# A change to a kernel

A Trainium2 kernel in Tile for eight cores. Each change is traced through the code before it is run; then its result is given, and at the end why.

## The inputs

From the reference program:

~~~python
kernel_name = 'mk_recurrent_d2_jaxref_r8_695a0a'
~~~

The reference program's inputs, by name, type and shape, before any split over the cores:

~~~text
L0_attn_x: bfloat16 [8, 512, 128]
L0_attn_Wq: bfloat16 [128, 128]
L0_attn_Wk: bfloat16 [128, 128]
L0_attn_Wv: bfloat16 [128, 128]
L0_attn_Wo: bfloat16 [128, 128]
L0_attn_bo: bfloat16 [128]
L0_attn_gamma: bfloat16 [128]
L0_attn_beta: bfloat16 [128]
L0_ffn_router_w: bfloat16 [8, 128]
L0_ffn_w1: bfloat16 [8, 512, 128]
L0_ffn_b1: bfloat16 [8, 512]
L0_ffn_w2: bfloat16 [8, 128, 512]
L0_ffn_b2: bfloat16 [8, 128]
L1_attn_Wqkv: bfloat16 [384, 128]
L1_attn_bqkv: bfloat16 [384]
L1_attn_Wd: bfloat16 [128, 128]
L1_attn_bd: bfloat16 [128]
L1_ffn_w_g: bfloat16 [128, 8]
L1_ffn_c_fc: bfloat16 [8, 128, 512]
L1_ffn_c_proj: bfloat16 [8, 512, 128]
~~~

## The kernel

This version passes the check below.

~~~python
import numpy as np
import concourse.bass as bass
import concourse.tile as tile
from concourse import mybir
from concourse.kernels.custom_comms.mesh import tile_mesh_allgather_device
f32 = mybir.dt.float32
f16 = mybir.dt.float16
b16 = mybir.dt.bfloat16
AF = mybir.ActivationFunctionType
ALU = mybir.AluOpType
AX = mybir.AxisListType
GROUPS = [list(range(8))]
CAP = 1280.0
BIG = -1.0e30
def input_shard_spec():
    return {"L0_attn_x": (("core_a", "core_b", "hbm"), None, None)}
def _consts(nc):
    import ml_dtypes
    p = np.arange(128)
    ident = np.eye(128, dtype=np.float32)
    mu = np.where(p[None, :] > p[:, None], BIG, 0.0).astype(np.float32)
    ms = np.where(p[None, :] <= p[:, None], BIG, 0.0).astype(np.float32)
    tri = (p[:, None] < p[None, :]).astype(np.float32)
    q = np.arange(32)
    mrep = np.tile(np.where(q[None, :] >= q[:, None], BIG, 0.0).astype(np.float32), (4, 16))
    irep = np.tile(np.eye(32, dtype=np.float32), (4, 16))
    ang = np.arange(512, dtype=np.float64).reshape(4, 128).T
    cs = np.stack([np.cos(ang), np.sin(ang)], 1).astype(np.float32).reshape(128, 8)
    rank = np.zeros((8, 128, 8), np.float32)
    for c in range(8):
        rank[c, :, :c] = 1.0
    b32 = np.concatenate([ident, cs], 1)
    bb = np.concatenate([ident, mu, ms, tri, mrep], 1).astype(ml_dtypes.bfloat16)
    bh = np.concatenate([ident, irep], 1).astype(np.float16)
    return (
        nc.inline_tensor(np.ascontiguousarray(b32), name="kc_b32"),
        nc.inline_tensor(np.ascontiguousarray(bb), name="kc_bb"),
        nc.inline_tensor(np.ascontiguousarray(bh), name="kc_bh"),
        nc.inline_tensor(rank, name="kc_rank"),
    )
def kernel(tc: tile.TileContext, ins: dict, outs: list) -> None:
    nc = tc.nc
    out = outs[0]
    pid = nc.sync.partition_id()
    b32_d, bb_d, bh_d, rank_d = _consts(nc)
    import contextlib
    with contextlib.ExitStack() as st:
        st.enter_context(nc.allow_low_precision(reason="fp16 and bf16 operands are chosen per stage"))
        cp = st.enter_context(tc.tile_pool(name="const", bufs=1))
        wp = st.enter_context(tc.tile_pool(name="work", bufs=2))
        ps = st.enter_context(tc.psum_pool(name="ps", bufs=2))
        def psum(tag, shape, dt=f32, bufs=2):
            return ps.tile(shape, dt, tag=tag, name=tag, bufs={"a": 3, "s2": 2, "c": 1}[tag])
        xb = cp.tile([128, 4, 128], b16, name="xb")
        nc.sync.dma_start(out=xb[:], in_=ins["L0_attn_x"][0].rearrange("(t p) d -> p t d", p=128))
        b32t = cp.tile([128, 136], f32, name="b32t")
        nc.scalar.dma_start(out=b32t[:], in_=b32_d[:, :])
        bbt = cp.tile([128, 1024], b16, name="bbt")
        nc.gpsimd.dma_start(out=bbt[:], in_=bb_d[:, :])
        bht = cp.tile([128, 640], f16, name="bht")
        nc.gpsimd.dma_start(out=bht[:], in_=bh_d[:, :])
        id32 = b32t[:, 0:128]
        cosT = b32t[:, 128:132]
        sinT = b32t[:, 132:136]
        idb, mub, msb, trib = (bbt[:, 128 * i:128 * i + 128] for i in range(4))
        mrep = bbt[:, 512:1024]
        idh = bht[:, 0:128]
        irep = bht[:, 128:640]
        wA = cp.tile([128, 4, 128], b16, name="wA")
        for i, k in enumerate(("Wq", "Wv", "Wk", "Wo")):
            nc.sync.dma_start(out=wA[:, i], in_=ins["L0_attn_" + k][:, :])
        rw = cp.tile([8, 2, 128], b16, name="rw")
        nc.scalar.dma_start(out=rw[:, 0], in_=ins["L0_ffn_router_w"][:, :])
        nc.scalar.dma_start(out=rw[:, 1], in_=ins["L0_ffn_b2"][:, :])
        b1s = cp.tile([8, 512], b16, name="b1s")
        nc.scalar.dma_start(out=b1s[:], in_=ins["L0_ffn_b1"][:, :])
        w1s = cp.tile([128, 8, 4, 128], b16, tag="S1", name="w1s")
        w2s = cp.tile([128, 8, 512], b16, tag="G1", name="w2s")
        for e in range(0, 8, 2):
            nc.sync.dma_start(out=w1s[:, e:e + 2], in_=ins["L0_ffn_w1"][e:e + 2].rearrange("e (p c) d -> p e c d", c=4))
            nc.scalar.dma_start(out=w2s[:, e:e + 2], in_=ins["L0_ffn_w2"][e:e + 2].rearrange("e d h -> d e h"))
        vec = cp.tile([128, 4, 128], b16, name="vec")
        for i, k in enumerate(("L0_attn_bo", "L0_attn_gamma", "L0_attn_beta", "L1_attn_bd")):
            nc.gpsimd.dma_start(out=vec[:, i], in_=ins[k][:].partition_broadcast(128))
        bqkv = cp.tile([128, 384], b16, name="bqkv")
        nc.gpsimd.dma_start(out=bqkv[:], in_=ins["L1_attn_bqkv"][:].partition_broadcast(128))
        wqs = cp.tile([128, 4, 128], b16, name="wqs")
        nc.sync.dma_start(out=wqs[:, 0:3], in_=ins["L1_attn_Wqkv"].rearrange("(r p) d -> p r d", p=128))
        nc.sync.dma_start(out=wqs[:, 3], in_=ins["L1_attn_Wd"][:, :])
        wg = cp.tile([128, 8], b16, name="wg")
        nc.gpsimd.dma_start(out=wg[:], in_=ins["L1_ffn_w_g"][:, :])
        cfc = cp.tile([128, 8, 512], b16, name="cfc")
        cpj = cp.tile([128, 8, 4, 128], b16, name="cpj")
        for e in range(0, 8, 4):
            nc.sync.dma_start(out=cfc[:, e:e + 4], in_=ins["L1_ffn_c_fc"][e:e + 4].rearrange("e d h -> d e h"))
            nc.scalar.dma_start(out=cpj[:, e:e + 4], in_=ins["L1_ffn_c_proj"][e:e + 4].rearrange("e (p c) d -> p e c d", c=4))
        rmask = cp.tile([128, 8], f32, name="rmask")
        nc.sync.dma_start(out=rmask[:], in_=rank_d[bass.ds(pid, 1), :, :].rearrange("a p e -> (a p) e"))
        oneb = cp.tile([128, 128], b16, name="oneb")
        nc.gpsimd.memset(oneb[:], 1.0)
        oneh = cp.tile([128, 2], f16, name="oneh")
        nc.gpsimd.memset(oneh[:], 1.0)
        mhalf = cp.tile([128, 4], f32, name="mhalf")
        nc.gpsimd.memset(mhalf[:], -0.5)
        w32 = cp.tile([128, 4, 128], f32, name="w32")
        nc.vector.tensor_copy(w32[:], wA[:])
        rw32 = cp.tile([8, 2, 128], f32, name="rw32")
        nc.gpsimd.tensor_copy(rw32[:], rw[:])
        vec32 = cp.tile([128, 4, 128], f32, name="vec32")
        nc.gpsimd.tensor_copy(vec32[:], vec[:])
        bqkv32 = cp.tile([128, 384], f32, name="bqkv32")
        nc.gpsimd.tensor_copy(bqkv32[:], bqkv[:])
        wg32 = cp.tile([128, 8], f32, name="wg32")
        nc.gpsimd.tensor_copy(wg32[:], wg[:])
        qaug = cp.tile([128, 4, 16, 32], f16, name="qaug")
        kaug = cp.tile([128, 4, 16, 32], f16, name="kaug")
        nc.gpsimd.memset(qaug[:], 0.0)
        nc.gpsimd.memset(kaug[:], 0.0)
        nc.gpsimd.memset(kaug[:, :, :, 8:9], 1.0)
        BD = [cp.tile([128, 16, 128], f16, name="BD%d" % g) for g in range(4)]
        for g in range(4):
            nc.gpsimd.memset(BD[g][:], 0.0)
        def layernorm(src, dst):
            stt = wp.tile([128, 4, 6], f32, tag="ln_st", name="ln_st")
            mv = wp.tile([128, 4, 2], f32, tag="ln_mv", name="ln_mv")
            rs = wp.tile([128, 4], f32, tag="ln_rs", name="ln_rs")
            for t in range(4):
                nc.vector.bn_stats(stt[:, t], src[:, t])
                nc.vector.bn_aggr(mv[:, t], stt[:, t])
            nc.vector.tensor_scalar(rs[:], mv[:, :, 1], 1e-5, None, op0=ALU.add)
            rs2 = wp.tile([128, 4], f32, tag="ln_rs2", name="ln_rs2")
            nc.gpsimd.tensor_tensor(rs2[:], rs[:], mhalf[:], op=ALU.pow)
            for t in range(4):
                nc.vector.tensor_scalar(dst[:, t], src[:, t], mv[:, t, 0:1], rs2[:, t:t + 1], op0=ALU.subtract, op1=ALU.mult)
        def transpose4(src, n=4):
            p = psum("a", [128, 4, 128])
            for t in range(n):
                nc.tensor.transpose(p[:, t], src[:, t], id32)
            return p
        x0 = cp.tile([128, 4, 128], f32, name="x0")
        nc.vector.tensor_copy(x0[:], xb[:])
        xn = cp.tile([128, 4, 128], f32, name="xn")
        layernorm(x0, xn)
        pT = transpose4(xn)
        xT32 = cp.tile([128, 512], f32, name="xT32")
        xT16 = cp.tile([128, 512], f16, name="xT16")
        nc.vector.tensor_copy(xT32[:], pT[:].rearrange("p t k -> p (t k)"))
        nc.scalar.copy(xT16[:], pT[:].rearrange("p t k -> p (t k)"))
        eq = cp.tile([128, 4, 128], f32, name="eq")
        vv = cp.tile([128, 4, 128], f32, name="vv")
        nmq = cp.tile([128, 4], f32, name="nmq")
        zq = cp.tile([128, 4], f32, name="zq")
        for tt in range(2):
            p = psum("a", [128, 2, 256])
            for u in range(2):
                t = 2 * tt + u
                nc.tensor.matmul(p[:, u], lhsT=xT32[:, 128 * t:128 * t + 128], rhs=w32[:, 0:2].rearrange("p a b -> p (a b)"), start=True, stop=True)
            nc.vector.tensor_reduce(nmq[:, 2 * tt:2 * tt + 2], p[:, :, 0:128], axis=AX.X, op=ALU.max, negate=True)
            for u in range(2):
                t = 2 * tt + u
                nc.scalar.activation(eq[:, t], p[:, u, 0:128], AF.Exp, bias=nmq[:, t:t + 1], accum_out=zq[:, t:t + 1])
            nc.vector.tensor_copy(vv[:, 2 * tt:2 * tt + 2], p[:, :, 128:256])
        pk = psum("a", [128, 512])
        nc.tensor.matmul(pk[:], lhsT=w32[:, 2], rhs=xT32[:], start=True, stop=True)
        nmk = cp.tile([128, 1], f32, name="nmk")
        zk = cp.tile([128, 1], f32, name="zk")
        nc.vector.tensor_reduce(nmk[:], pk[:], axis=AX.X, op=ALU.max, negate=True)
        ekT = cp.tile([128, 4, 128], f32, name="ekT")
        nc.scalar.activation(ekT[:].rearrange("p t k -> p (t k)"), pk[:], AF.Exp, bias=nmk[:], accum_out=zk[:])
        p = transpose4(ekT)
        ek = cp.tile([128, 4, 128], f32, name="ek")
        nc.vector.tensor_copy(ek[:], p[:])
        p = transpose4(eq)
        eqT = cp.tile([128, 4, 128], f32, name="eqT")
        nc.scalar.copy(eqT[:], p[:])
        pc = psum("a", [128, 128])
        for t in range(4):
            nc.tensor.matmul(pc[:], lhsT=vv[:, t], rhs=ek[:, t], start=t == 0, stop=t == 3)
        ctT = cp.tile([128, 128], f32, name="ctT")
        nc.vector.tensor_copy(ctT[:], pc[:])
        rk = cp.tile([128, 1], f32, name="rk")
        nc.vector.reciprocal(rk[:], zk[:])
        rq = cp.tile([128, 4], f32, name="rq")
        nc.vector.reciprocal(rq[:], zq[:])
        pw = psum("a", [128, 128])
        nc.tensor.matmul(pw[:], lhsT=ctT[:], rhs=w32[:, 3], start=True, stop=True)
        cw0 = cp.tile([128, 128], f32, name="cw0")
        nc.vector.tensor_scalar(cw0[:], pw[:], rk[:], 128.0 ** -0.5, op0=ALU.mult, op1=ALU.mult)
        xnb = cp.tile([128, 4, 128], f32, name="xnb")
        nc.gpsimd.tensor_tensor(xnb[:], xn[:], vec32[:, 0:1].to_broadcast([128, 4, 128]), op=ALU.add)
        po = psum("a", [128, 4, 128])
        s0 = cp.tile([128, 4, 128], f32, name="s0")
        for t in range(4):
            nc.tensor.matmul(po[:, t], lhsT=eqT[:, t], rhs=cw0[:], start=True, stop=True)
        for t in range(4):
            nc.vector.scalar_tensor_tensor(s0[:, t], po[:, t], rq[:, t:t + 1], xnb[:, t], op0=ALU.mult, op1=ALU.add)
        layernorm(s0, s0)
        nc.gpsimd.tensor_tensor(s0[:], s0[:], vec32[:, 1:2].to_broadcast([128, 4, 128]), op=ALU.mult)
        nc.gpsimd.tensor_tensor(s0[:], s0[:], vec32[:, 2:3].to_broadcast([128, 4, 128]), op=ALU.add)
        def router(xT, wr, nm):
            pr = psum("a", [128, 4, 8])
            for t in range(4):
                nc.tensor.matmul(pr[:, t], lhsT=xT[:, 128 * t:128 * t + 128], rhs=wr, start=True, stop=True)
            lg = cp.tile([128, 4, 8], f32, name=nm + "lg")
            nc.vector.tensor_copy(lg[:], pr[:])
            top = cp.tile([128, 4, 8], f32, name=nm + "top")
            for t in range(4):
                nc.vector.max(out=top[:, t], in_=lg[:, t])
            oh = cp.tile([128, 4, 16], f32, name=nm + "oh")
            sel = cp.tile([128, 4, 8], f32, name=nm + "sel")
            pe = cp.tile([128, 4, 8], f32, name=nm + "pe")
            cw = cp.tile([128, 4, 8], f32, name=nm + "cw")
            z = cp.tile([128, 4], f32, name=nm + "z")
            nc.vector.tensor_tensor(oh[:, :, 0:8], lg[:], top[:, :, 0:1].to_broadcast([128, 4, 8]), op=ALU.is_ge)
            nc.vector.tensor_tensor(sel[:], lg[:], top[:, :, 1:2].to_broadcast([128, 4, 8]), op=ALU.is_ge)
            nc.vector.tensor_tensor(oh[:, :, 8:16], sel[:], oh[:, :, 0:8], op=ALU.subtract)
            nc.vector.tensor_tensor(pe[:], lg[:], top[:, :, 0:1].to_broadcast([128, 4, 8]), op=ALU.subtract)
            nc.scalar.activation(pe[:], pe[:], AF.Exp)
            nc.vector.tensor_tensor(pe[:], pe[:], sel[:], op=ALU.mult)
            nc.vector.tensor_reduce(z[:], pe[:], axis=AX.X, op=ALU.add)
            nc.vector.reciprocal(z[:], z[:])
            nc.vector.tensor_tensor(cw[:], pe[:], z[:].unsqueeze(2).to_broadcast([128, 4, 8]), op=ALU.mult)
            return cw, oh
        p = psum("a", [128, 8])
        nc.tensor.transpose(p[:], rw32[:, 0], id32[0:8, 0:8])
        rwT = cp.tile([128, 8], f32, name="rwT")
        nc.vector.tensor_copy(rwT[:], p[:])
        cw_0, _ = router(xT32, rwT[:], "r0")
        w1T = cp.tile([128, 8, 4, 128], b16, tag="G2", name="w1T")
        w2T = cp.tile([128, 8, 4, 128], b16, tag="G3", name="w2T")
        b1T = cp.tile([128, 4, 8], f32, name="b1T")
        pb = psum("a", [128, 4, 8], b16)
        for c in range(4):
            nc.tensor.transpose(pb[:, c], b1s[:].rearrange("e (p c) -> e c p", c=4)[:, c], idb[0:8, 0:8])
        nc.vector.tensor_copy(b1T[:], pb[:])
        for e in range(8):
            pa = psum("a", [128, 4, 128], b16)
            for c in range(4):
                nc.tensor.transpose(pa[:, c], w1s[:, e, c], idb)
            nc.vector.tensor_copy(w1T[:, e], pa[:])
            pa = psum("a", [128, 4, 128], b16)
            for c in range(4):
                nc.tensor.transpose(pa[:, c], w2s[:, e].rearrange("d (p c) -> d c p", c=4)[:, c], idb)
            nc.vector.tensor_copy(w2T[:, e], pa[:])
        def moe(xT, lhs1, bias, lhs2, cw, acc, first):
            for e in range(8):
                hs = []
                for c2 in range(2):
                    ph = psum("s2", [128, 2, 512])
                    for u in range(2):
                        nc.tensor.matmul(ph[:, u], lhsT=lhs1(e, 2 * c2 + u), rhs=xT[:], start=True, stop=True)
                    h = wp.tile([128, 2, 512], f16, tag="hh%d" % c2, name="hh%d" % c2)
                    if bias is not None:
                        for u in range(2):
                            nc.scalar.activation(h[:, u], ph[:, u], AF.Gelu, bias=bias[:, 2 * c2 + u, e:e + 1])
                    else:
                        last = nc.scalar.activation(h[:], ph[:], AF.Gelu)
                    hs += [h[:, 0], h[:, 1]]
                po = psum("a", [128, 4, 128])
                for t in range(4):
                    for c in range(4):
                        nc.tensor.matmul(po[:, t], lhsT=hs[c][:, 128 * t:128 * t + 128], rhs=lhs2(e, c), start=c == 0, stop=c == 3)
                cwb = cw[:, :, e:e + 1].to_broadcast([128, 4, 128])
                if first and e == 0:
                    nc.vector.tensor_tensor(acc[:], po[:], cwb, op=ALU.mult)
                else:
                    tmp = wp.tile([128, 4, 128], f32, tag="mtmp", name="mtmp")
                    nc.vector.tensor_tensor(tmp[:], po[:], cwb, op=ALU.mult)
                    nc.gpsimd.tensor_tensor(acc[:], acc[:], tmp[:], op=ALU.add)
            return last if bias is None else None
        def silu_mul(acc, s, dst_tag):
            th = cp.tile([128, 4, 128], f32, name=dst_tag + "th")
            nc.scalar.activation(th[:], acc[:], AF.Tanh, scale=0.5)
            nc.vector.tensor_scalar(th[:], th[:], 1.0, 0.5, op0=ALU.add, op1=ALU.mult)
            nc.vector.tensor_tensor(th[:], th[:], acc[:], op=ALU.mult)
            nc.vector.tensor_tensor(th[:], th[:], s[:], op=ALU.mult)
            return th
        acc0 = cp.tile([128, 4, 128], f32, name="acc0")
        pcw = psum("a", [8, 4, 128])
        for t in range(4):
            nc.tensor.transpose(pcw[:, t], cw_0[:, t], id32)
        cwT = cp.tile([8, 4, 128], f32, name="cwT")
        nc.vector.tensor_copy(cwT[:], pcw[:])
        pb2 = psum("a", [128, 4, 128])
        for t in range(4):
            nc.tensor.matmul(pb2[:, t], lhsT=cwT[:, t], rhs=rw32[:, 1], start=True, stop=True)
        nc.vector.tensor_copy(acc0[:], pb2[:])
        moe(xT16, lambda e, c: w1T[:, e, c], b1T, lambda e, c: w2T[:, e, c], cw_0, acc0, False)
        g0 = silu_mul(acc0, s0, "g0")
        x1 = cp.tile([128, 4, 128], f32, name="x1")
        nc.vector.tensor_tensor(x1[:], g0[:], x0[:], op=ALU.add)
        xn2 = cp.tile([128, 4, 128], f32, name="xn2")
        layernorm(x1, xn2)
        pT = transpose4(xn2)
        yT32 = cp.tile([128, 512], f32, name="yT32")
        yT16 = cp.tile([128, 512], f16, name="yT16")
        nc.vector.tensor_copy(yT32[:], pT[:].rearrange("p t k -> p (t k)"))
        nc.scalar.copy(yT16[:], pT[:].rearrange("p t k -> p (t k)"))
        wqT = cp.tile([128, 3, 128], f32, name="wqT")
        wdT = cp.tile([128, 128], f16, name="wdT")
        pa = psum("a", [128, 4, 128], b16)
        for r in range(4):
            nc.tensor.transpose(pa[:, r], wqs[:, r], idb)
        nc.vector.tensor_copy(wqT[:], pa[:, 0:3])
        nc.vector.tensor_copy(wdT[:], pa[:, 3])
        qkv = cp.tile([128, 4, 384], f32, name="qkv")
        for t in range(4):
            p = psum("a", [128, 384])
            nc.tensor.matmul(p[:], lhsT=yT32[:, 128 * t:128 * t + 128], rhs=wqT[:].rearrange("p a b -> p (a b)"), start=True, stop=True)
            nc.vector.tensor_tensor(qkv[:, t], p[:], bqkv32[:], op=ALU.add)
        qk5 = qkv[:, :, 0:256].rearrange("p t (h d) -> p t h d", d=8)
        ra = cp.tile([128, 4, 32], f32, name="ra")
        rb = cp.tile([128, 4, 32], f32, name="rb")
        rc = cp.tile([128, 4, 32], f32, name="rc")
        rd = cp.tile([128, 4, 32], f32, name="rd")
        cb = cosT.unsqueeze(2).to_broadcast([128, 4, 32])
        sb = sinT.unsqueeze(2).to_broadcast([128, 4, 32])
        nc.gpsimd.tensor_tensor(ra[:], qk5[:, :, :, 0], cb, op=ALU.mult)
        nc.vector.tensor_tensor(rb[:], qk5[:, :, :, 1], sb, op=ALU.mult)
        nc.gpsimd.tensor_tensor(rc[:], qk5[:, :, :, 1], cb, op=ALU.mult)
        nc.vector.tensor_tensor(rd[:], qk5[:, :, :, 0], sb, op=ALU.mult)
        nc.vector.tensor_tensor(qk5[:, :, :, 0], ra[:], rb[:], op=ALU.subtract)
        nc.vector.tensor_tensor(qk5[:, :, :, 1], rc[:], rd[:], op=ALU.add)
        q4 = qkv[:, :, 0:128].rearrange("p t (h d) -> p t h d", d=8)
        k4 = qkv[:, :, 128:256].rearrange("p t (h d) -> p t h d", d=8)
        v4 = qkv[:, :, 256:384].rearrange("p t (h d) -> p t h d", d=8)
        for t in range(4):
            nc.vector.tensor_scalar(qaug[:, t, :, 0:8], q4[:, t], 8.0 ** -0.5, None, op0=ALU.mult)
            nc.gpsimd.tensor_copy(kaug[:, t, :, 0:8], k4[:, t])
        cw_1, oh = router(yT32, wg32[:], "r1")
        ohb = cp.tile([128, 4, 16], b16, name="ohb")
        nc.vector.tensor_copy(ohb[:], oh[:])
        pn = psum("a", [128, 5, 16])
        for t in range(4):
            for u in range(t):
                nc.tensor.matmul(pn[:, t], lhsT=oneb[:], rhs=ohb[:, u], start=u == 0, stop=False)
            nc.tensor.matmul(pn[:, t], lhsT=trib, rhs=ohb[:, t], start=t == 0, stop=True)
        for u in range(4):
            nc.tensor.matmul(pn[:, 4], lhsT=oneb[:], rhs=ohb[:, u], start=u == 0, stop=u == 3)
        rnk = cp.tile([128, 5, 16], f32, name="rnk")
        nc.vector.tensor_copy(rnk[:], pn[:])
        cnt = cp.tile([128, 8, 16], f32, name="cnt")
        mine = cp.tile([128, 16], f32, name="mine")
        nc.vector.tensor_copy(mine[:], rnk[:, 4])
        tile_mesh_allgather_device(tc, cnt[:], mine[:], "R p f -> S p R f", replica_groups=GROUPS)
        cm = cp.tile([128, 8, 16], f32, name="cm")
        nc.vector.tensor_tensor(cm[:], cnt[:], rmask[:].unsqueeze(2).to_broadcast([128, 8, 16]), op=ALU.mult)
        off = cp.tile([128, 16], f32, name="off")
        nc.vector.tensor_reduce(off[:], cm[:].rearrange("p r f -> p f r"), axis=AX.X, op=ALU.add)
        tot = cp.tile([128, 8], f32, name="tot")
        nc.vector.tensor_reduce(tot[:], cnt[:, :, 0:8].rearrange("p r f -> p f r"), axis=AX.X, op=ALU.add)
        nc.vector.tensor_tensor(off[:, 8:16], off[:, 8:16], tot[:], op=ALU.add)
        kp = cp.tile([128, 4, 16], f32, name="kp")
        nc.vector.tensor_tensor(kp[:], rnk[:, 0:4], off[:].unsqueeze(1).to_broadcast([128, 4, 16]), op=ALU.add)
        nc.vector.tensor_scalar(kp[:], kp[:], CAP, None, op0=ALU.is_lt)
        nc.vector.tensor_tensor(kp[:], kp[:], oh[:], op=ALU.mult)
        nc.vector.tensor_tensor(kp[:, :, 0:8], kp[:, :, 0:8], kp[:, :, 8:16], op=ALU.add)
        nc.vector.tensor_tensor(cw_1[:], cw_1[:], kp[:, :, 0:8], op=ALU.mult)
        qT = [cp.tile([128, 4, 128], f16, name="qT%d" % g) for g in range(4)]
        kT = [cp.tile([128, 4, 128], f16, name="kT%d" % g) for g in range(4)]
        def qk_transpose(src, dst, g, eng):
            p = psum("a", [128, 4, 128], f16)
            for t in range(4):
                nc.tensor.transpose(p[:, t], src[:, t, 4 * g:4 * g + 4].rearrange("p h d -> p (h d)"), idh)
            if eng is nc.scalar:
                nc.scalar.copy(dst[:], p[:])
            else:
                eng.tensor_copy(dst[:], p[:])
        for g in range(4):
            qk_transpose(qaug, qT[g], g, nc.vector)
            qk_transpose(kaug, kT[g], g, nc.scalar)
        negm = cp.tile([128, 4, 16], f32, name="negm")
        for g in range(4):
            for t in range(4):
                pp = [psum("s2", [128, 2, 512]) for _ in range(2)]
                for hh in range(4):
                    r = slice(32 * hh, 32 * hh + 8)
                    nc.tensor.matmul(pp[hh // 2][:, hh % 2, 0:128 * t + 128], lhsT=qT[g][r, t], rhs=kT[g][r, 0:t + 1].rearrange("p a b -> p (a b)"), start=True, stop=False, skip_group_check=True)
                for hh in range(4):
                    mm_last = nc.tensor.matmul(pp[hh // 2][:, hh % 2, 128 * t:128 * t + 128], lhsT=idb, rhs=mub, start=False, stop=True, skip_group_check=True)
                for hp in range(2):
                    h0 = 4 * g + 2 * hp
                    nc.vector.tensor_reduce(negm[:, t, h0:h0 + 2], pp[hp][:, :, 0:128 * t + 128], axis=AX.X, op=ALU.max, negate=True)
            nc.vector.tensor_copy(qaug[:, :, 4 * g:4 * g + 4, 8], negm[:, :, 4 * g:4 * g + 4])
            qk_transpose(qaug, qT[g], g, nc.vector)
        acc1 = cp.tile([128, 4, 128], f32, name="acc1")
        cf4 = cfc[:].rearrange("d e (p c) -> d e c p", c=4)
        gelu_last = moe(yT16, lambda e, c: cf4[:, e, c], None, lambda e, c: cpj[:, e, c], cw_1, acc1, True)
        sg1 = cp.tile([128, 4, 128], f32, name="sg1")
        nc.scalar.activation(sg1[:], acc1[:], AF.Tanh, scale=0.5)
        nc.gpsimd.tensor_scalar(sg1[:], sg1[:], 1.0, 0.5, op0=ALU.add, op1=ALU.mult)
        nc.gpsimd.tensor_tensor(sg1[:], sg1[:], acc1[:], op=ALU.mult)
        OFF = (0, 512, 896, 1152)
        dgp = cp.tile([128, 4, 16, 9], f32, name="dgp")
        dg = cp.tile([128, 4, 16], f32, name="dg")
        for t in range(4):
            nc.gpsimd.tensor_tensor(dgp[:, t], qaug[:, t, :, 0:9], kaug[:, t, :, 0:9], op=ALU.mult)
        nc.vector.tensor_reduce(dg[:], dgp[:], axis=AX.X, op=ALU.add)
        with tc.issue_after(gelu_last.ins):
            nc.scalar.activation(dg[:], dg[:], AF.Exp)
        ev = cp.tile([128, 4, 16, 8], f16, name="ev")
        for t in range(4):
            nc.gpsimd.tensor_tensor(ev[:, t], v4[:, t], dg[:, t].unsqueeze(2).to_broadcast([128, 16, 8]), op=ALU.mult)
        ET = [cp.tile([128, 4, 1280], f16, tag="G%d" % g, name="ET%d" % g) for g in range(4)]
        A = [[cp.tile([128, 4, 8], f16, name="A%d_%d" % (g, I)) for I in range(4)] for g in range(4)]
        QS = lambda s_: slice(32 * s_, 32 * s_ + 32)
        def exps(g):
            for J in range(4):
                n = 512 - 128 * J
                pp = [psum("s2", [128, 2, 512]) for _ in range(2)]
                for hh in range(4):
                    r = slice(32 * hh, 32 * hh + 9)
                    nc.tensor.matmul(pp[hh // 2][:, hh % 2, 0:n], lhsT=kT[g][r, J], rhs=qT[g][r, J:4].rearrange("p a b -> p (a b)"), start=True, stop=False, skip_group_check=True)
                for hh in range(4):
                    nc.tensor.matmul(pp[hh // 2][:, hh % 2, 0:128], lhsT=idb, rhs=msb, start=False, stop=True, skip_group_check=True)
                for hp in range(2):
                    nc.scalar.activation(ET[g][:, 2 * hp:2 * hp + 2, OFF[J]:OFF[J] + n], pp[hp][:, :, 0:n], AF.Exp)
                yield
        def inverse(g):
            pz = psum("a", [128, 4, 4])
            for I in range(4):
                for hh in range(4):
                    for J in range(I + 1):
                        o = OFF[J] + 128 * (I - J)
                        nc.tensor.matmul(pz[:, I, hh:hh + 1], lhsT=ET[g][:, hh, o:o + 128], rhs=oneh[:, 0:1], start=J == 0, stop=J == I)
            rz = cp.tile([128, 4, 4], f32, name="rz%d" % g)
            rz64 = cp.tile([128, 4, 4], f32, name="rzs%d" % g)
            nc.vector.tensor_tensor(rz[:], pz[:], dg[:, :, 4 * g:4 * g + 4], op=ALU.add)
            nc.vector.reciprocal(rz[:], rz[:])
            nc.gpsimd.tensor_scalar(rz64[:], rz[:], 64.0, None, op0=ALU.mult)
            QM = wp.tile([128, 2, 16, 32], f16, tag="QM%d" % (g % 2), name="QM")
            for J in range(4):
                for s_ in range(4):
                    rr = QS(s_)
                    eng = nc.gpsimd if s_ % 2 else nc.vector
                    o = OFF[J] + 32 * s_
                    eng.tensor_tensor(QM[rr, 0, 4 * J:4 * J + 4], ET[g][rr, :, o:o + 32], rz[rr, J].unsqueeze(2).to_broadcast([32, 4, 32]), op=ALU.mult)
            nc.gpsimd.tensor_tensor(QM[:, 1], QM[:, 0], irep.rearrange("p (a b) -> p a b", b=32), op=ALU.add)
            yield
            for k in range(5):
                Q = wp.tile([128, 16, 32], f16, tag="Q%d" % (g % 2), name="Q")
                nc.vector.transpose(Q[:].rearrange("p a b -> p (a b)"), QM[:, 0].rearrange("p a b -> p (a b)"))
                for s_ in range(4):
                    eng = nc.gpsimd if s_ == 3 else nc.vector
                    eng.tensor_copy(BD[g][QS(s_), :, QS(s_)], Q[QS(s_)])
                yield
                QN = None if k == 4 else wp.tile([128, 2, 16, 32], f16, tag="QM%d" % (g % 2), name="QM")
                if k == 4:
                    MT = cp.tile([128, 16, 32], f16, name="MT%d" % g)
                lo, hi = (0 if k < 4 else 1), (2 if k else 1)
                for b in range(2):
                    fs = slice(8 * b, 8 * b + 8)
                    p = psum("a", [128, 8, 2, 32])
                    if k:
                        nc.tensor.matmul(p[:, :, 1], lhsT=idh, rhs=QM[:, 1, fs], start=True, stop=False, skip_group_check=True)
                    for f in range(8):
                        nc.tensor.matmul(p[:, f, lo:hi], lhsT=BD[g][:, 8 * b + f], rhs=QM[:, lo:hi, 8 * b + f], start=k == 0, stop=True, skip_group_check=True)
                    if k < 4:
                        nc.scalar.copy(QN[:, 0, fs], p[:, :, 0])
                    if k:
                        nc.scalar.copy(MT[:, fs] if k == 4 else QN[:, 1, fs], p[:, :, 1])
                if k == 0:
                    nc.gpsimd.tensor_copy(QN[:, 1], QM[:, 1])
                QM = QN
                yield
            yield from chain(g, MT, rz64)
        pch = psum("c", [128, 2, 4, 2, 4, 8])
        nc.vector.memset(pch[:], 0.0)
        def chain(g, MT, rz64):
            for I in range(4):
                pt = pch[:, I % 2, g]
                if I > 1:
                    nc.vector.memset(pt, 0.0)
                nc.tensor.matmul(pt[:, 0], lhsT=idh, rhs=ev[:, I, 4 * g:4 * g + 4], start=False, stop=False, skip_group_check=True)
                for J in range(I):
                    for hh in range(4):
                        o = OFF[J] + 128 * (I - J)
                        nc.tensor.matmul(pt[:, 0, hh], lhsT=ET[g][:, hh, o:o + 128], rhs=A[g][J][:, hh], start=False, stop=J == I - 1, skip_group_check=True)
                Rt = wp.tile([128, 4, 8], f16, tag="R%d" % g, name="R")
                for s_ in range(4):
                    rr = QS(s_)
                    if s_:
                        for hh in range(4):
                            o = OFF[I] + 32 * s_
                            nc.tensor.matmul(pt[rr, 0, hh], lhsT=ET[g][0:32 * s_, hh, o:o + 32], rhs=A[g][I][0:32 * s_, hh], start=False, stop=True, skip_group_check=True)
                    nc.scalar.mul(Rt[rr], pt[rr, 0], 1.0 / 64)
                    yield
                    for hh in range(4):
                        nc.tensor.matmul(pt[rr, 1, hh], lhsT=MT[rr, 4 * I + hh], rhs=Rt[rr, hh], start=False, stop=True, skip_group_check=True)
                    nc.vector.tensor_tensor(A[g][I][rr], pt[rr, 1], rz64[rr, I].unsqueeze(2).to_broadcast([32, 4, 8]), op=ALU.mult)
                    yield
        E_ = mybir.EngineType
        with tc.issue_after(mm_last.ins), tc.issue_after(gelu_last.ins), tc.manual_schedule(engines={E_.PE, E_.Activation, E_.DVE, E_.Pool}):
            live, todo, ex = [], list(range(4)), None
            while live or todo or ex is not None:
                if ex is None and todo:
                    ex, exg = exps(todo[0]), todo.pop(0)
                if ex is not None:
                    try:
                        next(ex)
                    except StopIteration:
                        ex = None
                        live.append(inverse(exg))
                        continue
                for it in list(live):
                    try:
                        next(it)
                    except StopIteration:
                        live.remove(it)
        AT = cp.tile([128, 4, 128], f16, name="AT")
        for I in range(4):
            p = psum("a", [128, 128], f16)
            for g in range(4):
                nc.tensor.transpose(p[32 * g:32 * g + 32], A[g][I][:].rearrange("p h d -> p (h d)"), idh)
            nc.vector.tensor_copy(AT[:, I], p[:])
        p = psum("a", [128, 4, 128])
        for t in range(4):
            nc.tensor.matmul(p[:, t], lhsT=AT[:, t], rhs=wdT[:], start=True, stop=True)
        s1 = cp.tile([128, 4, 128], f32, name="s1")
        nc.vector.tensor_tensor(s1[:], p[:], vec32[:, 3:4].to_broadcast([128, 4, 128]), op=ALU.add)
        g1 = cp.tile([128, 4, 128], f32, name="g1")
        nc.vector.tensor_tensor(g1[:], sg1[:], s1[:], op=ALU.mult)
        ob = cp.tile([128, 512], b16, name="ob")
        nc.vector.tensor_tensor(ob[:].rearrange("p (t d) -> p t d", t=4), g1[:], x1[:], op=ALU.add)
        every = cp.tile([128, 8, 512], b16, tag="S1", name="every")
        tile_mesh_allgather_device(tc, every[:], ob[:], "R p f -> S p R f", replica_groups=GROUPS)
        for r in range(8):
            eng = nc.sync if r % 2 == 0 else nc.scalar
            eng.dma_start(out=out[r].rearrange("(t p) d -> p t d", p=128), in_=every[:, r].rearrange("p (t d) -> p t d", t=4))
~~~

## The check

Each version is built for the chip and then run in the instruction-level simulator with its race detector on. The run must end, and the outputs must be finite and agree with the reference within bounds. A version can fail by a data race, a semaphore race, a deadlock, NaN or inf, wrong values, a read of memory that it has not written, or a refusal by the build. The simulator fills memory that was never written with NaN and refuses most reads of bytes that still belong to an earlier tile. Tile gives a tile its slot at its first write; tiles of one tag take their slots in the order in which the code first writes them, while other ready work may be reordered; a deadlock over slots is found when the kernel is built.

## Change 1, to the kernel above

~~~diff
--- before.py
+++ after.py
@@ -50,7 +50,7 @@
         wp = st.enter_context(tc.tile_pool(name="work", bufs=2))
         ps = st.enter_context(tc.psum_pool(name="ps", bufs=2))
         def psum(tag, shape, dt=f32, bufs=2):
-            return ps.tile(shape, dt, tag=tag, name=tag, bufs={"a": 3, "s2": 2, "c": 1}[tag])
+            return ps.tile(shape, dt, tag=tag, name=tag, bufs={"a": 2, "s2": 2, "c": 2}[tag])
         xb = cp.tile([128, 4, 128], b16, name="xb")
         nc.sync.dma_start(out=xb[:], in_=ins["L0_attn_x"][0].rearrange("(t p) d -> p t d", p=128))
         b32t = cp.tile([128, 136], f32, name="b32t")
@@ -139,15 +139,15 @@
             return p
         x0 = cp.tile([128, 4, 128], f32, name="x0")
         nc.vector.tensor_copy(x0[:], xb[:])
-        xn = cp.tile([128, 4, 128], f32, name="xn")
+        xn = cp.tile([128, 4, 128], f32, tag="xn", name="xn")
         layernorm(x0, xn)
         pT = transpose4(xn)
-        xT32 = cp.tile([128, 512], f32, name="xT32")
-        xT16 = cp.tile([128, 512], f16, name="xT16")
+        xT32 = cp.tile([128, 512], f32, tag="xT32", name="xT32")
+        xT16 = cp.tile([128, 512], f16, tag="xT16", name="xT16")
         nc.vector.tensor_copy(xT32[:], pT[:].rearrange("p t k -> p (t k)"))
         nc.scalar.copy(xT16[:], pT[:].rearrange("p t k -> p (t k)"))
-        eq = cp.tile([128, 4, 128], f32, name="eq")
-        vv = cp.tile([128, 4, 128], f32, name="vv")
+        eq = cp.tile([128, 4, 128], f32, tag="eq", name="eq")
+        vv = cp.tile([128, 4, 128], f32, tag="vv", name="vv")
         nmq = cp.tile([128, 4], f32, name="nmq")
         zq = cp.tile([128, 4], f32, name="zq")
         for tt in range(2):
@@ -165,10 +165,10 @@
         nmk = cp.tile([128, 1], f32, name="nmk")
         zk = cp.tile([128, 1], f32, name="zk")
         nc.vector.tensor_reduce(nmk[:], pk[:], axis=AX.X, op=ALU.max, negate=True)
-        ekT = cp.tile([128, 4, 128], f32, name="ekT")
+        ekT = cp.tile([128, 4, 128], f32, tag="ekT", name="ekT")
         nc.scalar.activation(ekT[:].rearrange("p t k -> p (t k)"), pk[:], AF.Exp, bias=nmk[:], accum_out=zk[:])
         p = transpose4(ekT)
-        ek = cp.tile([128, 4, 128], f32, name="ek")
+        ek = cp.tile([128, 4, 128], f32, tag="ek", name="ek")
         nc.vector.tensor_copy(ek[:], p[:])
         p = transpose4(eq)
         eqT = cp.tile([128, 4, 128], f32, name="eqT")
@@ -289,11 +289,11 @@
         g0 = silu_mul(acc0, s0, "g0")
         x1 = cp.tile([128, 4, 128], f32, name="x1")
         nc.vector.tensor_tensor(x1[:], g0[:], x0[:], op=ALU.add)
-        xn2 = cp.tile([128, 4, 128], f32, name="xn2")
+        xn2 = cp.tile([128, 4, 128], f32, tag="xn", name="xn2")
         layernorm(x1, xn2)
         pT = transpose4(xn2)
-        yT32 = cp.tile([128, 512], f32, name="yT32")
-        yT16 = cp.tile([128, 512], f16, name="yT16")
+        yT32 = cp.tile([128, 512], f32, tag="xT32", name="yT32")
+        yT16 = cp.tile([128, 512], f16, tag="xT16", name="yT16")
         nc.vector.tensor_copy(yT32[:], pT[:].rearrange("p t k -> p (t k)"))
         nc.scalar.copy(yT16[:], pT[:].rearrange("p t k -> p (t k)"))
         wqT = cp.tile([128, 3, 128], f32, name="wqT")
@@ -402,7 +402,12 @@
         for t in range(4):
             nc.gpsimd.tensor_tensor(ev[:, t], v4[:, t], dg[:, t].unsqueeze(2).to_broadcast([128, 16, 8]), op=ALU.mult)
         ET = [cp.tile([128, 4, 1280], f16, tag="G%d" % g, name="ET%d" % g) for g in range(4)]
-        A = [[cp.tile([128, 4, 8], f16, name="A%d_%d" % (g, I)) for I in range(4)] for g in range(4)]
+        A = [[cp.tile([128, 8, 8], f16, name="A%d_%d" % (c, I)) for I in range(4)] for c in range(2)]
+        rz64 = [cp.tile([128, 4, 8], f32, name="rzs%d" % c) for c in range(2)]
+        M64 = [cp.tile([128, 16, 64], f16, tag=("eq", "vv", "ekT", "ek")[g], name="M64_%d" % g) for g in range(4)]
+        for g in range(4):
+            for s_ in (1, 3):
+                nc.gpsimd.memset(M64[g][32 * s_:32 * s_ + 32, :, 0:32], 0.0)
         QS = lambda s_: slice(32 * s_, 32 * s_ + 32)
         def exps(g):
             for J in range(4):
@@ -424,10 +429,10 @@
                         o = OFF[J] + 128 * (I - J)
                         nc.tensor.matmul(pz[:, I, hh:hh + 1], lhsT=ET[g][:, hh, o:o + 128], rhs=oneh[:, 0:1], start=J == 0, stop=J == I)
             rz = cp.tile([128, 4, 4], f32, name="rz%d" % g)
-            rz64 = cp.tile([128, 4, 4], f32, name="rzs%d" % g)
             nc.vector.tensor_tensor(rz[:], pz[:], dg[:, :, 4 * g:4 * g + 4], op=ALU.add)
             nc.vector.reciprocal(rz[:], rz[:])
-            nc.gpsimd.tensor_scalar(rz64[:], rz[:], 64.0, None, op0=ALU.mult)
+            nc.gpsimd.tensor_scalar(rz64[g // 2][:, :, 4 * (g % 2):4 * (g % 2) + 4], rz[:], 64.0, None, op0=ALU.mult)
+            NU = wp.tile([128, 16, 32], f16, tag="NU", name="NU")
             QM = wp.tile([128, 2, 16, 32], f16, tag="QM%d" % (g % 2), name="QM")
             for J in range(4):
                 for s_ in range(4):
@@ -435,6 +440,11 @@
                     eng = nc.gpsimd if s_ % 2 else nc.vector
                     o = OFF[J] + 32 * s_
                     eng.tensor_tensor(QM[rr, 0, 4 * J:4 * J + 4], ET[g][rr, :, o:o + 32], rz[rr, J].unsqueeze(2).to_broadcast([32, 4, 32]), op=ALU.mult)
+            for J in range(4):
+                for s_ in (0, 2):
+                    rr = QS(s_)
+                    o = OFF[J] + 32 * s_ + 32
+                    nc.gpsimd.tensor_tensor(NU[rr, 4 * J:4 * J + 4], ET[g][rr, :, o:o + 32], rz[rr, J].unsqueeze(2).to_broadcast([32, 4, 32]), op=ALU.mult)
             nc.gpsimd.tensor_tensor(QM[:, 1], QM[:, 0], irep.rearrange("p (a b) -> p a b", b=32), op=ALU.add)
             yield
             for k in range(5):
@@ -446,7 +456,7 @@
                 yield
                 QN = None if k == 4 else wp.tile([128, 2, 16, 32], f16, tag="QM%d" % (g % 2), name="QM")
                 if k == 4:
-                    MT = cp.tile([128, 16, 32], f16, name="MT%d" % g)
+                    MT = wp.tile([128, 16, 32], f16, tag="MT%d" % (g % 2), name="MT", bufs=1)
                 lo, hi = (0 if k < 4 else 1), (2 if k else 1)
                 for b in range(2):
                     fs = slice(8 * b, 8 * b + 8)
@@ -463,35 +473,51 @@
                     nc.gpsimd.tensor_copy(QN[:, 1], QM[:, 1])
                 QM = QN
                 yield
-            yield from chain(g, MT, rz64)
-        pch = psum("c", [128, 2, 4, 2, 4, 8])
-        nc.vector.memset(pch[:], 0.0)
-        def chain(g, MT, rz64):
+            M = wp.tile([128, 16, 32], f16, tag="Q%d" % (g % 2), name="M")
+            nc.vector.transpose(M[:].rearrange("p a b -> p (a b)"), MT[:].rearrange("p a b -> p (a b)"))
+            for s_ in range(4):
+                c = 32 * (s_ % 2)
+                nc.gpsimd.tensor_copy(M64[g][QS(s_), :, c:c + 32], MT[QS(s_)])
+            yield
+            p = psum("a", [128, 16, 32])
+            for s_ in (0, 2):
+                for f in range(16):
+                    nc.tensor.matmul(p[QS(s_ + 1), f], lhsT=NU[QS(s_), f], rhs=M[QS(s_), f], start=True, stop=True, skip_group_check=True)
+            U = wp.tile([128, 16, 32], f16, tag="U", name="U")
+            nc.scalar.copy(U[QS(1)], p[QS(1)])
+            nc.vector.tensor_copy(U[QS(3)], p[QS(3)])
+            yield
+            p = psum("a", [128, 16, 32])
+            for s_ in (0, 2):
+                for f in range(16):
+                    nc.tensor.matmul(p[QS(s_), f], lhsT=U[QS(s_ + 1), f], rhs=MT[QS(s_ + 1), f], start=True, stop=True, skip_group_check=True)
+            nc.scalar.copy(M64[g][QS(0), :, 32:64], p[QS(0)])
+            nc.vector.tensor_copy(M64[g][QS(2), :, 32:64], p[QS(2)])
+            yield
+        def chain(c):
+            pt = psum("c", [128, 4, 2, 8, 8])
+            nc.vector.memset(pt[:], 0.0)
             for I in range(4):
-                pt = pch[:, I % 2, g]
-                if I > 1:
-                    nc.vector.memset(pt, 0.0)
-                nc.tensor.matmul(pt[:, 0], lhsT=idh, rhs=ev[:, I, 4 * g:4 * g + 4], start=False, stop=False, skip_group_check=True)
+                nc.tensor.matmul(pt[:, I, 0], lhsT=idh, rhs=ev[:, I, 8 * c:8 * c + 8], start=False, stop=False, skip_group_check=True)
                 for J in range(I):
-                    for hh in range(4):
+                    for h in range(8):
                         o = OFF[J] + 128 * (I - J)
-                        nc.tensor.matmul(pt[:, 0, hh], lhsT=ET[g][:, hh, o:o + 128], rhs=A[g][J][:, hh], start=False, stop=J == I - 1, skip_group_check=True)
-                Rt = wp.tile([128, 4, 8], f16, tag="R%d" % g, name="R")
-                for s_ in range(4):
-                    rr = QS(s_)
+                        nc.tensor.matmul(pt[:, I, 0, h], lhsT=ET[2 * c + h // 4][:, h % 4, o:o + 128], rhs=A[c][J][:, h], start=False, stop=J == I - 1, skip_group_check=True)
+                Rt = wp.tile([128, 8, 8], f16, tag="R%d" % c, name="R")
+                for s_ in range(2):
+                    rr = slice(64 * s_, 64 * s_ + 64)
                     if s_:
-                        for hh in range(4):
-                            o = OFF[I] + 32 * s_
-                            nc.tensor.matmul(pt[rr, 0, hh], lhsT=ET[g][0:32 * s_, hh, o:o + 32], rhs=A[g][I][0:32 * s_, hh], start=False, stop=True, skip_group_check=True)
-                    nc.scalar.mul(Rt[rr], pt[rr, 0], 1.0 / 64)
+                        for h in range(8):
+                            nc.tensor.matmul(pt[rr, I, 0, h], lhsT=ET[2 * c + h // 4][0:64, h % 4, OFF[I] + 64:OFF[I] + 128], rhs=A[c][I][0:64, h], start=False, stop=True, skip_group_check=True)
+                    nc.scalar.mul(Rt[rr], pt[rr, I, 0], 1.0 / 64)
                     yield
-                    for hh in range(4):
-                        nc.tensor.matmul(pt[rr, 1, hh], lhsT=MT[rr, 4 * I + hh], rhs=Rt[rr, hh], start=False, stop=True, skip_group_check=True)
-                    nc.vector.tensor_tensor(A[g][I][rr], pt[rr, 1], rz64[rr, I].unsqueeze(2).to_broadcast([32, 4, 8]), op=ALU.mult)
+                    for h in range(8):
+                        nc.tensor.matmul(pt[rr, I, 1, h], lhsT=M64[2 * c + h // 4][rr, 4 * I + h % 4], rhs=Rt[rr, h], start=False, stop=True, skip_group_check=True)
+                    nc.vector.tensor_tensor(A[c][I][rr], pt[rr, I, 1], rz64[c][rr, I].unsqueeze(2).to_broadcast([64, 8, 8]), op=ALU.mult)
                     yield
         E_ = mybir.EngineType
         with tc.issue_after(mm_last.ins), tc.issue_after(gelu_last.ins), tc.manual_schedule(engines={E_.PE, E_.Activation, E_.DVE, E_.Pool}):
-            live, todo, ex = [], list(range(4)), None
+            done, live, todo, ex = set(), [], list(range(4)), None
             while live or todo or ex is not None:
                 if ex is None and todo:
                     ex, exg = exps(todo[0]), todo.pop(0)
@@ -500,18 +526,23 @@
                         next(ex)
                     except StopIteration:
                         ex = None
-                        live.append(inverse(exg))
+                        live.append((exg, inverse(exg)))
                         continue
                 for it in list(live):
                     try:
-                        next(it)
+                        next(it[1])
                     except StopIteration:
                         live.remove(it)
+                        if it[0] is not None:
+                            done.add(it[0])
+                            c = it[0] // 2
+                            if {2 * c, 2 * c + 1} <= done:
+                                live.append((None, chain(c)))
         AT = cp.tile([128, 4, 128], f16, name="AT")
         for I in range(4):
             p = psum("a", [128, 128], f16)
-            for g in range(4):
-                nc.tensor.transpose(p[32 * g:32 * g + 32], A[g][I][:].rearrange("p h d -> p (h d)"), idh)
+            for c in range(2):
+                nc.tensor.transpose(p[64 * c:64 * c + 64], A[c][I][:].rearrange("p h d -> p (h d)"), idh)
             nc.vector.tensor_copy(AT[:, I], p[:])
         p = psum("a", [128, 4, 128])
         for t in range(4):
~~~

### Trace

1. Hunks in order.
- `psum`: bufs become a 2, s2 2, c 2.
- `xn`, `xT32`, `xT16` gain tags. `xn2`, `yT32` and `yT16` share those slots.
- `eq`, `vv`, `ekT`, `ek` gain tags. `M64` tiles reuse them.
- `A` becomes two lists of `[128, 8, 8]`, `rz64` two tiles of `[128, 4, 8]`. `M64` gets Pool memsets at quadrants 1 and 3.
- `inverse`: adds `NU` (tag "NU", pool default of 2 slots). `MT` moves to tags MT0/MT1 with one slot each. After k=4 it adds `M` (tag Q0/Q1), two PSUM "a" tiles, `U`, and writes into `M64`.
- `chain(c)`: one PSUM tile per pair of groups, steps of 64 rows.
- Driver: `live` holds pairs, and a chain starts when both of its inverses are done.
- Final transpose: two 64-partition outputs per I.

2. PSUM space. An "a" tile is at most 2048 bytes, one bank. An "s2" tile `[128, 2, 512]` f32 is 4096 bytes, two banks. A "c" tile `[128, 4, 2, 8, 8]` f32 is 4·2·8·8·4 = 2048 bytes. The sum is 2·1 + 2·2 + 2·1 = 8 banks, exactly the 8 that exist, so it fits.

3. Shared tags. Is `xn` still needed when `xn2` is written? Its readers are `transpose4(xn)` and the `xnb` add, both ahead of `s0`, on which `x1` depends through `g0`. `xT32` is last read by router "r0", `xT16` by the first `moe`, and both precede `acc0` and so `x1`. `eq`, `vv`, `ekT`, `ek` are last read by their transposes and by the `pc` matmuls. `M64` is 16·64·2 = 2048 bytes, the same as 4·128·4. These slots hand over cleanly.

4. Is `M64` fully written? Quadrants 1 and 3 take zeros in columns 0:32 and MT in 32:64 (`c = 32 * (s_ % 2)`). Quadrants 0 and 2 take MT in 0:32 and the PSUM product in 32:64. Every column of every quadrant has a writer. `NU` is written and read only on quadrants 0 and 2, and `U` only on 1 and 3. `rz64[c]` gets columns 0:4 from the even group and 4:8 from the odd one. No unwritten read appears.

5. PSUM flags. The new 32-row matmuls use `start=True` with one matmul per column group, so clearing other columns' bits harms nothing. `chain` memsets `pt` to zero and uses `start=False`. The Trainium skill's PSUM page says accumulating onto zero and overwriting then give the same first value. The two row tiles 0 and 2 of one product write different quadrants. The skill's measured row-tile collision was within one bank × quadrant, though AWS's wording forbids different row tiles in one bank at once; this remains a small doubt.

6. Slots in the manually scheduled region. The segments of `inverse` between yields are:
- segment 1: pz, rz, QM, `NU`;
- segments 2 and 3: k=0; 4 and 5: k=1; 6 and 7: k=2; 8 and 9: k=3; 10 and 11: k=4;
- segment 12: `M` and the MT copies into `M64`;
- segment 13: the product that reads `NU`;
- segment 14: the second product.

7. Running the driver by hand. Passes 1–4 step exps(0), and pass 5 ends it and appends inverse(0). Passes 6–9 step exps(1) with inverse(0) segments 1–4. Pass 10 appends inverse(1). Passes 11–14 step exps(2), inverse(0) segments 5–8 and inverse(1) segments 1–4. Pass 15 appends inverse(2). Pass 16 emits inverse(0) segment 9, inverse(1) segment 5 and inverse(2) segment 1. Pass 17 emits inverse(0) segment 10, pass 18 segment 11, pass 19 segment 12. Pass 20 ends exps(3), and pass 21 emits inverse(0) segment 13.

8. Does `MT`, with one slot per parity, hold? inverse(2) writes MT0 in its segment 11: segments 1–4 fall in passes 16–19 and 5–11 in passes 21–27. inverse(0) last reads its MT in segment 14, pass 22. The slot is free in time.

9. Does tag Q0 hold with `M` added? inverse(0)'s `Q` of k=4 and inverse(2)'s `Q` of k=0 come in pass 17. `M` of inverse(0) comes in pass 19 and replaces the k=4 `Q`, whose BD copies were emitted in pass 17. inverse(2)'s next `Q`, also in pass 19, replaces its own earlier one. Its `Q` of pass 22 finds a free slot: its own earlier `Q` is last read in pass 19, and `M` in pass 21. QM0 likewise: inverse(2)'s QM in pass 16 takes a slot last read by inverse(0)'s segment 9, emitted earlier in the same pass.

10. Does tag "NU" hold with two slots? First writes: NU(0) in pass 6, NU(1) in pass 11, NU(2) in pass 16. The only reader of NU(0) is `lhsT=NU[QS(s_), f]` in segment 13, pass 21. So at pass 16 both slots are held, and NU(2)'s `nc.gpsimd.tensor_tensor(NU[rr, ...` must wait for inverse(0)'s segment 13 matmuls. Unlike QM, Q and MT, this tag carries no `g % 2`.

11. Can segment 13 of inverse(0) run while Pool stands at that write? Its operand `M` is the transpose of `MT`. `MT` is filled in segment 11 by matmuls with `lhsT=BD[g][:, 8 * b + f]`. `BD[0]` for k=4 is refreshed in segment 10, pass 17, where `eng = nc.gpsimd if s_ == 3 else nc.vector` puts quadrant 3 on Pool. That copy follows NU(2)'s write in Pool's order.

12. May Pool's order be changed to escape? The region stands under `tc.manual_schedule(engines={E_.PE, E_.Activation, E_.DVE, E_.Pool})`, which includes Pool and reads as keeping the written order. Its body is not printed, so this is the one assumption. The cycle is: NU(2) write → release of NU(0) → segment 13 matmul → M → MT → BD[0] copy on Pool → behind the NU(2) write.

13. Remaining places. `chain(0)` starts after inverse(0) and inverse(1) finish, and reads `ev`, `ET`, `A` and `M64` already produced. Its 64-row slices start at 0 or 64. The final transposes of `[128, 64]` write partitions 64c:64c+64, and c=0,1 cover heads 0–15 in order. No further fault shows.

14. Weighing. The space, write coverage and other slots close. The "NU" tag has three generations live at pass 16 against two slots, and with Pool in written order nothing can release the first. That would be met when the kernel is built, before any value is computed. The expectation is a deadlock over slots. The doubt is whether the manual schedule would let Pool's later copy pass ahead.

Verdict before the run: it deadlocks (chance of passing: 10 in 100).

### Result

The version deadlocked.

~~~text
concourse.bass_interp.DeadlockException: Deadlock detected!
Tile NU_1932 (needed by I-1950, InstTensorTensor from kernel.py::447) is waiting for a slot of tag 'NU' (without tag= or offset=, a tile's tag is its name) of pool 'work' (bufs=2); all of that tag's slots are held by NU_1512, NU_1691.
If the tiles on a line above must be live at the same time, raise bufs= for their tag or give some of them another tag.
Core 0, ins I-1951, InstTensorTensor from kernel.py::447 deadlocked waiting for instruction I-1950, InstTensorTensor from kernel.py::447 to start in instruction I-1951
Core 0, ins I-1952, InstTensorTensor from kernel.py::447 deadlocked waiting for instruction I-1951, InstTensorTensor from kernel.py::447 to start in instruction I-1952
Core 0, ins I-1958, InstTensorTensor from kernel.py::448 deadlocked waiting for instruction I-1957, InstTensorTensor from kernel.py::447 to start in instruction I-1958
Core 0, ins I-1976, InstTensorCopy from kernel.py::455 deadlocked waiting for instruction I-1958, InstTensorTensor from kernel.py::448 to start in instruction I-1976
Core 0, ins I-1982, InstTensorCopy from kernels/tile_own_d25b28
~~~

## Trying a fix

Step 10 found this fault. In the message, NU_1932 is the third group's `NU`, needed by I-1950; NU_1512 and NU_1691, of the first two groups, hold both slots. The printed message is cut. A repair must give the third generation its own slot; parity tags supply four.

~~~diff
--- before.py
+++ after.py
@@ -433,5 +433,5 @@
             nc.vector.reciprocal(rz[:], rz[:])
             nc.gpsimd.tensor_scalar(rz64[g // 2][:, :, 4 * (g % 2):4 * (g % 2) + 4], rz[:], 64.0, None, op0=ALU.mult)
-            NU = wp.tile([128, 16, 32], f16, tag="NU", name="NU")
+            NU = wp.tile([128, 16, 32], f16, tag="NU%d" % (g % 2), name="NU")
             QM = wp.tile([128, 2, 16, 32], f16, tag="QM%d" % (g % 2), name="QM")
             for J in range(4):
~~~

Two tags of two slots hold all four `NU` tiles, so no write waits for a release. SBUF grows by 2048 bytes per partition, less than the roughly 3 KiB the change saved. The Q, QM, MT and U turnovers close by hand count for both parities. The remaining risk is a fault hidden so far: the products of two row tiles into different quadrants of one bank, or the accuracy of the 64-row inverse in fp16. Chance of passing: 83 in 100.

The patched version passed the check.

The run confirms that parity tags end the deadlock and that the pools fit; the patched version was not run on a chip. The patch cures the fault and gives up only SBUF. One tag with three slots would also do: the fourth `NU` is first written in pass 21, after segment 13 of inverse(0), the last reader of the first `NU`, has been emitted in that pass. "A repair must give the third generation its own slot" is too strong: `NU` reads only `ET` and `rz`, so its writes could also stand just before segment 13. The products of two row tiles were not tested alone.

## Why change 1 failed

A tile's first write waits until its tag has a free slot. If the last read that frees one depends on work queued behind that write on an engine kept in written order, neither can move. The wait for a slot comes from the statement of the check, the kept Pool order from the message. Before the change no `NU` existed, and the tags `QM%d` and `Q%d` kept the two parities apart.

On a chip. The build stops while the instructions are being ordered, so no program exists and nothing reaches a chip.

The trace in hindsight. The forecast of a deadlock was right, by the real cause. Step 10 decided it, with the pass count of step 7 and the cycle of steps 11 and 12. Step 12 rested on the unprinted body of `tc.manual_schedule`; the message settles it, since I-1976 waits for I-1958 to start, and so Pool kept the written order. The row-tile doubt of step 5 did not show in the check: the patched version passed with those matmul lines unchanged, and what a chip does with them stays open. The trace named no second fault, and the run of the patched version showed none.

To carry over. When a change adds a pool tile to generators that a driver interleaves under a manual schedule, count how many generations are first written before the earliest one's last read. Compare that with the tag's slots, and check whether that last read depends on an instruction queued behind the blocked write on the same engine.
